# A change to a kernel

A Trainium2 kernel in Tile for eight cores. Each change is traced through the code before it is run; then its result is given, and at the end why.

## The inputs

From the reference program:

~~~python
kernel_name = 'mk_prb_d1_jaxref_r4_463ead'
~~~

The reference program's inputs, by name, type and shape, before any split over the cores:

~~~text
L0_attn_q: bfloat16 [8, 512, 256]
L0_attn_k: bfloat16 [1, 1024, 256]
L0_attn_v: bfloat16 [1, 1024, 256]
L0_attn_scale_factor: bfloat16 [1]
L0_attn_dropout_p: bfloat16 [1]
L0_ffn_Wfc_s: bfloat16 [256, 1024]
L0_ffn_bfc_s: bfloat16 [1024]
L0_ffn_Wproj_s: bfloat16 [1024, 256]
L0_ffn_bproj_s: bfloat16 [256]
L0_ffn_Wr: bfloat16 [256, 8]
L0_ffn_Wfc: bfloat16 [8, 256, 1024]
L0_ffn_bfc: bfloat16 [8, 1024]
L0_ffn_Wproj: bfloat16 [8, 1024, 256]
L0_ffn_bproj: bfloat16 [8, 256]
~~~

## The kernel

This version passes the check below.

~~~python
import concourse.bass as bass
from concourse import mybir
from concourse.libnrt import PhysicalAddress, get_dma_mask_from_physical, logical_to_physical_core_id
from concourse.masks import make_identity
BF = mybir.dt.bfloat16
F32 = mybir.dt.float32
I32 = mybir.dt.int32
U32 = mybir.dt.uint32
ACT = mybir.ActivationFunctionType
ALU = mybir.AluOpType
AX = mybir.AxisListType
P, T, D, S, HID, NE = 128, 4, 256, 1024, 1024, 8
NH = HID // P
ROWS = 512
CBS = (40, 40, 40, 28, 20, 12, 8, 0)
CB = max(CBS)
C = P + CB
OV = ROWS - P
BOOST = (16384.0, 8192.0)
SYNC = mybir.DependencyInfo(mybir.DependencyClass.Sync, mybir.DependencyReason.DATA)
def input_shard_spec():
    return {"L0_attn_q": (("core_a", "core_b", "hbm"), None, None)}
def kernel(tc, ins, outs):
    nc = tc.nc
    out = outs[0]
    q, k, v = ins["L0_attn_q"], ins["L0_attn_k"], ins["L0_attn_v"]
    xs = nc.dram_tensor("xs_disp", [NE * ROWS, D], BF)
    ys = nc.dram_tensor("ys_disp", [NE * ROWS, D], BF)
    xsv = xs[:, :].rearrange("(g r) d -> g r d", g=NE // 2)
    ysv = ys[:, :].rearrange("(g r) d -> g r d", g=NE // 2)
    def rows_a(v, g):
        return v[g, 0:2 * P].rearrange("(r s) d -> r s d", s=2)
    def rows_b(v, g):
        return v[g, 2 * P:2 * P + 2 * CBS[2 * g]]
    with (
        tc.sbuf_pool(name="cst", bufs=1) as cst,
        tc.sbuf_pool(name="wk", bufs=2) as wk,
        tc.psum_pool(name="ps", bufs=2) as ps,
    ):
        def bank(shape, dt, name, tag):
            return ps.tile(shape, dt, name=name, tag=tag)
        def after(dma, inst):
            tc.add_manual_dep(dma.ins, inst.ins.name, SYNC, reason="keeps the DMA queues short while rows are dispatched")
        with tc.manual_schedule():
            x = cst.tile([P, T, D], BF, name="x")
            qv = q[0].rearrange("(t p) d -> p t d", p=P)
            nc.sync.dma_start(out=x[:, 0:2, :], in_=qv[:, 0:2, :])
            nc.scalar.dma_start(out=x[:, 2:4, :], in_=qv[:, 2:4, :])
            wr = cst.tile([P, 2, NE], BF, name="wr")
            nc.scalar.dma_start(out=wr[:], in_=ins["L0_ffn_Wr"].rearrange("(c p) e -> p c e", p=P))
            wfs = cst.tile([P, 2, HID], BF, name="wfs")
            nc.sync.dma_start(out=wfs[:], in_=ins["L0_ffn_Wfc_s"].rearrange("(c p) h -> p c h", p=P))
            wf = [cst.tile([P, 2, HID], BF, name=f"wf{e}") for e in range(NE)]
            wp = [cst.tile([P, NH, D], BF, name=f"wp{e}") for e in range(NE)]
            def src(w, e):
                return w[e] if e < 2 else w[bass.ds(at[e], 1)].rearrange("o a b -> (o a) b")
            def load_wf(e):
                return nc.sync.dma_start(out=wf[e][:], in_=src(ins["L0_ffn_Wfc"], e).rearrange("(c p) h -> p c h", p=P))
            def load_wp(e):
                return nc.sync.dma_start(out=wp[e][:], in_=src(ins["L0_ffn_Wproj"], e).rearrange("(h p) d -> p h d", p=P))
            load_wf(0)
            zero = cst.tile([P, 3 * D], BF, name="zero")
            nc.vector.memset(zero[:], 0.0)
            wt = cst.tile([P, 512], BF, name="wt")
            nc.vector.memset(wt[:], 0.0)
            bfr = cst.tile([72, P], BF, name="bfr")
            nc.sync.dma_start(out=bfr[0:64, :], in_=ins["L0_ffn_bfc"].rearrange("e (h p) -> (e h) p", p=P))
            nc.sync.dma_start(out=bfr[64:72, :], in_=ins["L0_ffn_bfc_s"].rearrange("(h p) -> h p", p=P))
            bp9 = cst.tile([P, D], BF, name="bp9")
            nc.gpsimd.memset(bp9[:], 0.0)
            ksb = cst.tile([P, 8, D], BF, name="ksb")
            wps = cst.tile([P, NH, D], BF, name="wps")
            vsb = cst.tile([P, 8, D], BF, name="vsb")
            nc.sync.dma_start(out=wps[:], in_=ins["L0_ffn_Wproj_s"].rearrange("(h p) d -> p h d", p=P))
            nc.sync.dma_start(out=xsv[1:, 0:2 * C].rearrange("g (p i) d -> p g (i d)", i=3),
                              in_=zero[0:2 * C // 3].unsqueeze(1).broadcast_to([2 * C // 3, NE // 2 - 1, 3 * D]))
            nc.sync.dma_start(out=ksb[:], in_=k[0].rearrange("(j p) d -> p j d", p=P))
            load_wp(0)
            load_wf(1)
            load_wp(1)
            ident = cst.tile([P, P], BF, name="ident")
            make_identity(nc, ident[:])
            onesf = cst.tile([1, P], F32, name="onesf")
            nc.vector.memset(onesf[:], 1.0)
            epst = cst.tile([P, 1], F32, name="epst")
            nc.vector.memset(epst[:], 1e-5)
            warm = cst.tile([P, 1], F32, name="warm")
            nc.scalar.activation(warm[:], epst[:], ACT.Sqrt, bias=epst[:])
            ones = cst.tile([P, P], BF, name="ones")
            nc.vector.memset(ones[:], 1.0)
            neg1 = cst.tile([P, P], BF, name="neg1")
            nc.vector.memset(neg1[:], -1.0)
            upper = cst.tile([P, P], BF, name="upper")
            nc.gpsimd.memset(upper[:], 1.0)
            nc.gpsimd.affine_select(out=upper[:], in_=upper[:], pattern=[[1, P]], compare_op=ALU.is_gt,
                                    fill=0.0, base=0, channel_multiplier=-1)
            eio = cst.tile([P, NE], F32, name="eio")
            nc.gpsimd.iota(eio[:], pattern=[[1, NE]], base=0, channel_multiplier=0, allow_small_or_imprecise_dtypes=True)
            ekey = cst.tile([P, NE], F32, name="ekey")
            nc.gpsimd.iota(ekey[:], pattern=[[1, NE]], base=0, channel_multiplier=0, allow_small_or_imprecise_dtypes=True)
            nc.gpsimd.tensor_scalar(out=ekey[:], in0=ekey[:], scalar1=1.0 / 16, scalar2=None, op0=ALU.mult)
            for e in range(2):
                nc.gpsimd.memset(ekey[:, e:e + 1], BOOST[e])
            sio = cst.tile([P, C], BF, name="sio")
            nc.gpsimd.iota(sio[:], pattern=[[1, C]], base=1, channel_multiplier=0, allow_small_or_imprecise_dtypes=True)
            g9 = cst.tile([P, T, P], BF, name="g9")
            nc.gpsimd.memset(g9[:], 0.0)
            nc.gpsimd.memset(g9[:, :, 8:9], 1.0)
            nc.gpsimd.dma_start(out=bp9[0:8, :], in_=ins["L0_ffn_bproj"][:, :])
            nc.gpsimd.dma_start(out=bp9[8:9, :], in_=ins["L0_ffn_bproj_s"][:].unsqueeze(0))
            warm_ps = bank([P, 512], F32, "warm_ps", "s")
            def heat(n):
                for i in range(n):
                    nc.tensor.matmul(warm_ps[:], lhsT=wt[:, 0:P], rhs=wt[:], start=True, stop=True)
            heat(5)
            st = cst.tile([P, T, 6], F32, name="st")
            mv = cst.tile([P, T, 2], F32, name="mv")
            nr = cst.tile([P, T, 2], F32, name="nr")
            for t in range(T + 1):
                if t < T:
                    nc.vector.bn_stats(out=st[:, t, :], in_=x[:, t, :])
                if t > 0:
                    nc.vector.bn_aggr(out=mv[:, t - 1, :], in_=st[:, t - 1, :])
            sd = cst.tile([P, T], F32, name="sd")
            xT = cst.tile([P, T, 2, P], BF, name="xT")
            for g in range(2):
                pt = bank([P, 4, P], BF, "xT_ps", "tr")
                for i in range(4):
                    t, c = 2 * g + i // 2, i % 2
                    nc.tensor.transpose(pt[:, i, :], x[:, t, c * P:(c + 1) * P], ident[:])
                if g:
                    nc.scalar.activation(sd[:], mv[:, :, 1], ACT.Sqrt, bias=epst[:])
                nc.scalar.copy(xT[:, 2 * g:2 * g + 2].rearrange("p t c n -> p (t c) n"), pt[:])
            heat(2)
            rt_ps = bank([P, T + 1, NE], F32, "rt_ps", "y")
            lg_ps, cs_ps = rt_ps[:, 0:T], rt_ps[:, T]
            for c in range(2):
                nc.tensor.matmul(cs_ps, lhsT=neg1[:], rhs=wr[:, c, :], start=(c == 0), stop=(c == 1))
            for t in range(T):
                for c in range(2):
                    nc.tensor.matmul(lg_ps[:, t, :], lhsT=xT[:, t, c, :], rhs=wr[:, c, :], start=(c == 0), stop=(c == 1))
            heat(1)
            nc.scalar.activation(warm[:], epst[:], ACT.Gelu_apprx_tanh)
            mcs = cst.tile([P, T, NE], F32, name="mcs")
            lg = cst.tile([P, T, NE], F32, name="lg")
            nc.vector.reciprocal(nr[:, :, 0], sd[:])
            nc.vector.scalar_tensor_tensor(out=nr[:, :, 1], in0=mv[:, :, 0], scalar=-1.0, in1=nr[:, :, 0],
                                           op0=ALU.mult, op1=ALU.mult)
            xn = [cst.tile([P, D], BF, name=f"xn{t}") for t in range(T)]
            for t in range(T):
                (nc.gpsimd if t == 3 else nc.vector).tensor_scalar(out=xn[t][:], in0=x[:, t, :], scalar1=nr[:, t, 0:1], scalar2=nr[:, t, 1:2],
                                        op0=ALU.mult, op1=ALU.add)
            nc.vector.tensor_tensor(out=mcs[:], in0=mv[:, :, 0:1].broadcast_to([P, T, NE]),
                                    in1=cs_ps.unsqueeze(1).broadcast_to([P, T, NE]), op=ALU.mult)
            nc.vector.tensor_tensor(out=lg[:], in0=lg_ps, in1=mcs[:], op=ALU.add)
            xnT = cst.tile([P, 2, T * P], BF, name="xnT")
            pts = [bank([P, T * P], BF, "xnT_ps", "tr") for c in range(2)]
            for t in range(T):
                for c in range(2):
                    nc.tensor.transpose(pts[c][:, t * P:(t + 1) * P], xn[t][:, c * P:(c + 1) * P], ident[:])
            mx = cst.tile([P, T, 8], F32, name="mx")
            ix = cst.tile([P, T, 8], U32, name="ix")
            nc.vector.tensor_copy(xnT[:, 0, :], pts[0][:])
            nc.scalar.copy(xnT[:, 1, :], pts[1][:])
            for t in range(T):
                nc.vector.max(mx[:, t, :], lg[:, t, :])
            mm = cst.tile([P, T, NE], BF, name="mm")
            nc.vector.tensor_tensor(out=mm[:], in0=lg[:], in1=mx[:, :, 1:2].broadcast_to([P, T, NE]), op=ALU.is_ge)
            bf_ps = bank([P, 72], BF, "bf_ps", "s")
            nc.tensor.transpose(bf_ps[:], bfr[:], ident[0:72, 0:72])
            bfc = cst.tile([P, 72], F32, name="bfc")
            nc.vector.tensor_copy(bfc[:], bf_ps[:])
            for t in range(T):
                nc.vector.max_index(ix[:, t, :], mx[:, t, :], lg[:, t, :])
            ixf = cst.tile([P, T, 2], F32, name="ixf")
            nc.vector.tensor_copy(ixf[:], ix[:, :, 0:2])
            m12 = cst.tile([P, 2, T, NE], F32, name="m12")
            eiob = eio[:].unsqueeze(1).broadcast_to([P, T, NE])
            for j in range(2):
                nc.vector.tensor_tensor(out=m12[:, j], in0=eiob, in1=ixf[:, :, j:j + 1].broadcast_to([P, T, NE]), op=ALU.is_equal)
            gd = cst.tile([P, T], F32, name="gd")
            nc.vector.tensor_tensor(out=gd[:], in0=mx[:, :, 0], in1=mx[:, :, 1], op=ALU.subtract)
            nc.vector.tensor_tensor(out=gd[:], in0=gd[:], in1=nr[:, :, 0], op=ALU.mult)
            kx_ps = bank([P, 16], F32, "kx_ps", "y")
            xt_ps, bc_ps = kx_ps[:, 0:8], kx_ps[:, 8:16]
            for j in range(8):
                nc.tensor.matmul(xt_ps[:, j:j + 1], lhsT=x[0:1, j // 2, (j % 2) * P:(j % 2 + 1) * P], rhs=ones[0:1, 0:1],
                                 start=True, stop=True)
            nc.tensor.matmul(bc_ps, lhsT=onesf[:], rhs=nr[0:1, :, :].rearrange("p t s -> p (t s)"), start=True, stop=True)
            hsh = cst.tile([P, NH, T * P], BF, name="hsh")
            last = [None]
            def shared1(h):
                h_ps = bank([P, T * P], F32, "hsh_ps", "hs"[h % 2])
                for c in range(2):
                    nc.tensor.matmul(h_ps[:], lhsT=wfs[:, c, h * P:(h + 1) * P], rhs=xnT[:, c, :], start=(c == 0), stop=(c == 1))
                last[0] = nc.scalar.activation(hsh[:, h, :], h_ps[:], ACT.Gelu_apprx_tanh, bias=bfc[:, 64 + h:65 + h])
            shared1(0)
            rk_ps = bank([P, T, NE], F32, "rk_ps", "y")
            n_ps = bank([P, NE], F32, "n_ps", "tr")
            for i in range(T):
                nc.tensor.matmul(n_ps[:], lhsT=ones[:], rhs=mm[:, i, :], start=(i == 0), stop=(i == T - 1))
            for t in range(T):
                nc.tensor.matmul(rk_ps[:, t, :], lhsT=upper[:], rhs=mm[:, t, :], start=True, stop=(t == 0))
                for i in range(t):
                    nc.tensor.matmul(rk_ps[:, t, :], lhsT=ones[:], rhs=mm[:, i, :], start=False, stop=(i == t - 1))
            for h in range(1, 4):
                shared1(h)
            key = cst.tile([P, NE], F32, name="key")
            nc.vector.tensor_tensor(out=key[:], in0=n_ps[:], in1=ekey[:], op=ALU.add)
            rkm = cst.tile([P, T, NE], F32, name="rkm")
            nc.vector.scalar_tensor_tensor(out=rkm[:], in0=rk_ps[:, 0:T], scalar=1.0, in1=mm[:], op0=ALU.add, op1=ALU.mult)
            sel = cst.tile([P, T, 2 * C], BF, name="sel")
            def onehot(i):
                t, s = divmod(i, 2)
                nc.vector.tensor_scalar(out=sel[:, t, s * C:(s + 1) * C], in0=sio[:],
                                        scalar1=rkm[:, t, s:s + 1], scalar2=None, op0=ALU.is_equal)
            big = cst.tile([P, NE, NE], F32, name="big")
            nc.vector.tensor_tensor(out=big[:], in0=key[:].unsqueeze(1).broadcast_to([P, NE, NE]),
                                    in1=key[:].unsqueeze(2).broadcast_to([P, NE, NE]), op=ALU.is_gt)
            top = cst.tile([P, 8], F32, name="top")
            order = cst.tile([P, 8], U32, name="order")
            nc.vector.max(top[:], key[:])
            posn = cst.tile([P, NE], I32, name="posn")
            with nc.allow_low_precision(reason="a sum of eight zeros and ones, exact in int32"):
                nc.vector.tensor_reduce(out=posn[:], in_=big[:], axis=AX.X, op=ALU.add)
            nc.vector.max_index(order[:], top[:], key[:])
            region = cst.tile([P, NE], I32, name="region")
            ebase = cst.tile([P, NE], I32, name="ebase")
            nc.vector.tensor_scalar(out=region[:], in0=posn[:], scalar1=1, scalar2=(2 * ROWS).bit_length() - 1,
                                    op0=ALU.arith_shift_right, op1=ALU.arith_shift_left)
            onehot(0)
            nc.vector.scalar_tensor_tensor(out=ebase[:], in0=posn[:], scalar=1, in1=region[:], op0=ALU.bitwise_and, op1=ALU.bitwise_or)
            onehot(1)
            pos = cst.tile([P, T, NE], F32, name="pos")
            nc.vector.scalar_tensor_tensor(out=pos[:], in0=rk_ps[:], scalar=2.0, in1=ebase[:].unsqueeze(1).broadcast_to([P, T, NE]),
                                           op0=ALU.mult, op1=ALU.add)
            onehot(2)
            slf = cst.tile([P, 2, T], F32, name="slf")
            tmp = cst.tile([P, 2, T, NE], F32, name="tmp")
            nc.vector.tensor_tensor(out=tmp[:], in0=m12[:], in1=pos[:].unsqueeze(1).broadcast_to([P, 2, T, NE]), op=ALU.mult)
            onehot(3)
            nc.vector.tensor_reduce(out=slf[:], in_=tmp[:], axis=AX.X, op=ALU.add)
            onehot(4)
            sli = cst.tile([P, 2, T], I32, name="sli")
            nc.vector.tensor_copy(sli[:], slf[:])
            for i in range(5, 8):
                onehot(i)
            scat = []
            flag = cst.tile([P, 2], F32, name="flag")
            sent = []
            for t in range(T):
                for j in range(2):
                    i = nc.gpsimd.indirect_dma_start(out=xs[:, :], out_offset=bass.IndirectOffsetOnAxis(ap=sli[:, j, t:t + 1], axis=0),
                                                     in_=xn[t][:], in_offset=None)
                    for o in scat:
                        tc.declare_no_dep(i.ins, o.ins, reason="distinct slot rows")
                    scat.append(i)
                    if len(scat) in (5, 8):
                        sent.append(nc.gpsimd.memset(flag[:, len(sent):len(sent) + 1], 0.0))
            for h in range(4, 6):
                shared1(h)
            caps = cst.tile([P, NE], F32, name="caps")
            for p in range(NE):
                nc.vector.memset(caps[:, p:p + 1], P + CBS[p] + 0.5 + (BOOST[p] if p < 2 else 0.0))
            gs = cst.tile([P, T, 2], F32, name="gs")
            gt = cst.tile([P, T], F32, name="gt")
            nc.scalar.activation(gt[:], gd[:], ACT.Tanh, scale=0.5)
            for h in range(6, NH):
                shared1(h)
            at = [nc.values_load(order[0:1, p:p + 1], engines=[mybir.EngineType.SP], min_val=0, max_val=NE - 1) if p > 1 else p
                  for p in range(NE)]
            after(load_wf(2), last[0])
            for hf in range(2):
                r = slice(hf * NH // 2, (hf + 1) * NH // 2)
                after(nc.sync.dma_start(out=wp[2][:, r, :], in_=src(ins["L0_ffn_Wproj"], 2).rearrange("(h p) d -> p h d", p=P)[:, r, :]), sent[hf])
            xa = cst.tile([P, NE, D], BF, name="xa")
            xb = cst.tile([2 * CB, NE // 2, D], BF, name="xb")
            def load_xs(g):
                nc.sync.dma_start(out=xa[:, 2 * g:2 * g + 2, :], in_=rows_a(xsv, g))
                nc.sync.dma_start(out=xb[0:2 * CBS[2 * g], g, :], in_=rows_b(xsv, g))
            load_xs(1)
            load_wf(3)
            load_xs(2)
            load_wp(3)
            load_wf(4)
            load_xs(3)
            load_wp(4)
            for e in range(5, NE):
                load_wf(e)
                load_wp(e)
            nc.sync.dma_start(out=vsb[:], in_=v[0].rearrange("(j p) d -> p j d", p=P))
            nc.vector.tensor_scalar(out=gs[:, :, 0], in0=gt[:], scalar1=0.5, scalar2=0.5, op0=ALU.mult, op1=ALU.add)
            nc.vector.tensor_scalar(out=gs[:, :, 1], in0=gt[:], scalar1=-0.5, scalar2=0.5, op0=ALU.mult, op1=ALU.add)
            dg = cst.tile([P, T, 2, P], BF, name="dg")
            gm = cst.tile([P, 2, T, NE], F32, name="gm")
            for j in range(2):
                nc.vector.tensor_tensor(out=gm[:, j], in0=m12[:, j], in1=gs[:, :, j:j + 1].broadcast_to([P, T, NE]), op=ALU.mult)
            nc.vector.tensor_tensor(out=g9[:, :, 0:8], in0=gm[:, 0], in1=gm[:, 1], op=ALU.add)
            ks = cst.tile([P, 8, D], BF, name="ks")
            kT = cst.tile([P, 2, S], BF, name="kT")
            def kscale(j):
                nc.vector.tensor_scalar(out=ks[:, j, :], in0=ksb[:, j, :], scalar1=scl[:, j // 2, j % 2:j % 2 + 1], scalar2=None,
                                        op0=ALU.mult)
            def ktrans(i):
                hf, c = divmod(i, 2)
                pt = bank([P, 512], BF, "kT_ps", "tr")
                for j in range(4):
                    nc.tensor.transpose(pt[:, j * P:(j + 1) * P], ks[:, 4 * hf + j, c * P:(c + 1) * P], ident[:])
                nc.vector.tensor_copy(kT[:, c, hf * 512:(hf + 1) * 512], pt[:])
            att = {}
            def qk(t, hf):
                if hf == 0:
                    att[t] = []
                s_ps = bank([P, 512], F32, "s_ps", "hs"[t % 2])
                for c in range(2):
                    nc.tensor.matmul(s_ps[:], lhsT=xnT[:, c, t * P:(t + 1) * P],
                                     rhs=kT[:, c, hf * 512:(hf + 1) * 512], start=(c == 0), stop=(c == 1))
                att[t].append(s_ps)
            def smax(t):
                nm2 = wk.tile([P, 2], F32, name="nm2")
                for hf in range(2):
                    nc.vector.tensor_reduce(out=nm2[:, hf:hf + 1], in_=att[t][hf][:], axis=AX.X, op=ALU.max, negate=True)
                nmax = wk.tile([P, 1], F32, name="nmax")
                nc.vector.tensor_tensor(out=nmax[:], in0=nm2[:, 0:1], in1=nm2[:, 1:2], op=ALU.min)
                att[t].append(nmax)
            def sexp(t):
                s0, s1, nmax = att[t]
                pr = wk.tile([P, S], BF, name="pr")
                den2 = wk.tile([P, 2], F32, name="den2")
                for hf in range(2):
                    nc.scalar.activation(pr[:, hf * 512:(hf + 1) * 512], (s0, s1)[hf][:], ACT.Exp, bias=nmax[:],
                                         accum_out=den2[:, hf:hf + 1])
                att[t] = (pr, den2)
            def tp(t):
                pr, den2 = att[t]
                pT = []
                for hf in range(2):
                    pT.append(wk.tile([P, 512], BF, name=f"pT{hf}"))
                    pt = bank([P, 512], BF, "pT_ps", ("tr", "y")[hf])
                    for j in range(4):
                        nc.tensor.transpose(pt[:, j * P:(j + 1) * P], pr[:, (4 * hf + j) * P:(4 * hf + j + 1) * P], ident[:])
                    (nc.scalar.copy if (t, hf) in ((1, 0), (3, 1)) else nc.vector.tensor_copy)(pT[hf][:], pt[:])
                rden = wk.tile([P, 1], F32, name="rden")
                nc.vector.tensor_tensor(out=rden[:], in0=den2[:, 0:1], in1=den2[:, 1:2], op=ALU.add)
                nc.vector.reciprocal(rden[:], rden[:])
                att[t] = (pT, rden)
            pre = [cst.tile([P, D], F32, name=f"pre{t}") for t in range(T)]
            base = [cst.tile([P, D], F32, name=f"base{t}") for t in range(T)]
            gs2 = cst.tile([P, T, 2], F32, name="gs2")
            sli2 = cst.tile([P, 2, T], I32, name="sli2")
            def by_expert():
                w = cst.tile([P, T], F32, name="w")
                dif = cst.tile([P, 2, T], F32, name="dif")
                sl2 = cst.tile([P, 2, T], F32, name="sl2")
                at12 = cst.tile([P, 2, T], F32, name="at12")
                nc.vector.tensor_tensor(out=tmp[:], in0=m12[:], in1=posn[:].unsqueeze(1).unsqueeze(1).broadcast_to([P, 2, T, NE]), op=ALU.mult)
                nc.vector.tensor_reduce(out=at12[:], in_=tmp[:], axis=AX.X, op=ALU.add)
                nc.vector.tensor_tensor(out=w[:], in0=at12[:, 0], in1=at12[:, 1], op=ALU.is_gt)
                nc.vector.tensor_tensor(out=dif[:, 0], in0=slf[:, 1], in1=slf[:, 0], op=ALU.subtract)
                nc.vector.tensor_tensor(out=dif[:, 1], in0=gs[:, :, 1], in1=gs[:, :, 0], op=ALU.subtract)
                nc.vector.tensor_tensor(out=dif[:], in0=dif[:], in1=w[:].unsqueeze(1).broadcast_to([P, 2, T]), op=ALU.mult)
                for j in range(2):
                    op = (ALU.add, ALU.subtract)[j]
                    nc.vector.tensor_tensor(out=sl2[:, j], in0=slf[:, j], in1=dif[:, 0], op=op)
                    nc.vector.tensor_tensor(out=gs2[:, :, j], in0=gs[:, :, j], in1=dif[:, 1], op=op)
                nc.vector.tensor_copy(sli2[:], sl2[:])
            def diag(t):
                for j in range(2):
                    nc.vector.tensor_scalar(out=dg[:, t, j, :], in0=ident[:], scalar1=gs2[:, t, j:j + 1], scalar2=None, op0=ALU.mult)
            def pv(t, dst, acc):
                pT, rden = att[t]
                o_ps = bank([P, D], F32, "o_ps", "tr")
                for j in range(8):
                    nc.tensor.matmul(o_ps[:], lhsT=pT[j // 4][:, j % 4 * P:(j % 4 + 1) * P], rhs=vsb[:, j, :], start=(j == 0), stop=(j == 7))
                nc.vector.scalar_tensor_tensor(out=dst[:], in0=o_ps[:], scalar=rden[:], in1=acc, op0=ALU.mult, op1=ALU.add)
            gT = cst.tile([P, T * P], BF, name="gT")
            fps = {}
            def shared2(t, lo=0, hi=NH + 1):
                if lo == 0:
                    fps[t] = bank([P, D], F32, "f_ps", "y")
                for h in range(lo, hi):
                    if h < NH:
                        a, b = hsh[:, h, t * P:(t + 1) * P], wps[:, h, :]
                    else:
                        a, b = gT[:, t * P:(t + 1) * P], bp9[:]
                    nc.tensor.matmul(fps[t][:], lhsT=a, rhs=b, start=(h == 0), stop=(h == NH))
                if hi == NH + 1:
                    nc.vector.tensor_tensor(out=base[t][:], in0=fps[t][:], in1=x[:, t, :], op=ALU.add)
            def addrows(t):
                fps[t] = bank([P, D], F32, "f_ps", "yhsh"[t])
                for j in range(2):
                    nc.tensor.matmul(fps[t][:], lhsT=dg[:, t, j, :], rhs=gat[t][j][:], start=(j == 0), stop=(j == 1))
            def dispatch0():
                xe[0] = wk.tile([P, 2, 2 * C], BF, name="xe")
                for c in range(2):
                    pt = bank([P, 2 * C], F32, "xd_ps", "tr")
                    for t in range(T):
                        nc.tensor.matmul(pt[:], lhsT=xn[t][:, c * P:(c + 1) * P], rhs=sel[:, t, :], start=(t == 0), stop=(t == T - 1))
                    (nc.vector.tensor_copy, nc.scalar.copy)[c](xe[0][:, c, :], pt[:])
            xe, hs, yt, yps, y_of = {}, {}, {}, {}, {}
            dispatch0()
            bc = cst.tile([P, T, 2], F32, name="bc")
            nc.vector.tensor_copy(bc[:].rearrange("p t s -> p (t s)"), bc_ps)
            scl = cst.tile([P, T, 2], F32, name="scl")
            nc.vector.tensor_tensor(out=scl[:], in0=xt_ps.rearrange("p (t c) -> p t c", c=2),
                                    in1=bc[:, :, 0:1].broadcast_to([P, T, 2]), op=ALU.mult)
            nc.vector.tensor_tensor(out=scl[:], in0=scl[:], in1=bc[:, :, 1:2].broadcast_to([P, T, 2]), op=ALU.add)
            gT_ps = bank([P, T * P], BF, "gT_ps", "y")
            for t in range(T):
                nc.tensor.transpose(gT_ps[:, t * P:(t + 1) * P], g9[:, t, :], ident[:])
            nc.vector.tensor_copy(gT[:], gT_ps[:])
            def xpose(g):
                pt = bank([P, 2, 2 * C], BF, "xe_ps", "tr")
                cb = CBS[2 * g]
                for c in range(2):
                    for s in range(2):
                        nc.tensor.transpose(pt[:, c, s * P:(s + 1) * P], xa[:, 2 * g + s, c * P:(c + 1) * P], ident[:])
                    nc.tensor.transpose(pt[:, c, 2 * P:2 * P + 2 * cb], xb[0:2 * cb, g, c * P:(c + 1) * P], ident[0:2 * cb, 0:2 * cb])
                xe[g] = wk.tile([P, 2, 2 * C], BF, name="xe")
                xv = xe[g][:].rearrange("p c (s n) -> p c s n", s=2)
                for s in range(2):
                    nc.vector.tensor_copy(xv[:, :, s, 0:P], pt[:, :, s * P:(s + 1) * P])
                    m = CBS[2 * g + s]
                    if m:
                        nc.vector.tensor_copy(xv[:, :, s, P:P + m], pt[:, :, 2 * P:2 * P + 2 * m].rearrange("p c (r s) -> p c r s", s=2)[:, :, :, s])
            bfq = cst.tile([P, NE - 2, NH], F32, name="bfq")
            def bias_order():
                oq = cst.tile([P, NE - 2, NE], F32, name="oq")
                nc.vector.tensor_tensor(out=oq[:], in0=posn[:].unsqueeze(1).broadcast_to([P, NE - 2, NE]),
                                        in1=eio[:, 2:].unsqueeze(2).broadcast_to([P, NE - 2, NE]), op=ALU.is_equal)
                bq = cst.tile([P, NE - 2, NH, NE], F32, name="bq")
                nc.vector.tensor_tensor(out=bq[:], in0=bfc[:, 0:64].rearrange("p (e h) -> p h e", h=NH).unsqueeze(1).broadcast_to([P, NE - 2, NH, NE]),
                                        in1=oq[:].unsqueeze(2).broadcast_to([P, NE - 2, NH, NE]), op=ALU.mult)
                nc.vector.tensor_reduce(out=bfq[:], in_=bq[:], axis=AX.X, op=ALU.add)
            def mm1(e, h):
                g, s = divmod(e, 2)
                if h == 0:
                    hs[e] = wk.tile([P, NH, C], BF, name="hs")
                h_ps = bank([P, C], F32, "h_ps", ("h", "tr" if e == NE - 1 else "s")[h // 2 % 2])
                m = P + CBS[e]
                for c in range(2):
                    nc.tensor.matmul(h_ps[:, 0:m], lhsT=wf[e][:, c, h * P:(h + 1) * P], rhs=xe[g][:, c, s * C:s * C + m],
                                     start=(c == 0), stop=(c == 1))
                nc.scalar.activation(hs[e][:, h, 0:m], h_ps[:, 0:m], ACT.Gelu_apprx_tanh,
                                     bias=bfc[:, e * 8 + h:e * 8 + h + 1] if e < 2 else bfq[:, e - 2, h:h + 1])
            plan = [(range(0, 6), ()), (range(6, 12), ()), (range(12, 16), ()),
                    ((), (0, 1)), ((), (2, 3)), ((), (4, 5)), ((), (6,)), ((), (7,))]
            plan_6 = [((), ()), ((), ()), (range(16), ()), ((), range(8)), ((), ()), ((), ()), ((), ()), ((), ())]
            plan_last = [((), (0, 1)), ((), (2, 3)), ((), (4,)), ((), (5,)), ((), (6,)), ((), (7,)), ((), ()), ((), ())]
            gat = [[cst.tile([P, D], BF, name=f"gat{t}{j}") for j in range(2)] for t in range(T)]
            early = []
            def gather(t, j):
                return nc.gpsimd.indirect_dma_start(out=gat[t][j][:], out_offset=None, in_=ys[:, :],
                                                    in_offset=bass.IndirectOffsetOnAxis(ap=sli2[:, j, t:t + 1], axis=0))
            def store(dst, src):
                i = nc.sync.dma_start(out=dst, in_=src)
                for o in early:
                    tc.declare_no_dep(i.ins, o.ins, reason="rows of other experts")
            def mm2(e, i):
                g, s = divmod(e, 2)
                m, mg = CBS[e], CBS[2 * g]
                alone = g == NE // 2 - 1
                if i == 0:
                    yps[e] = [None, None]
                    if m and (s == 0 or alone):
                        yt[g] = wk.tile([P, 2, 2 * CB], BF, name="yt")
                        if CBS[2 * g + 1] < mg and not alone:
                            nc.gpsimd.memset(yt[g][:], 0.0)
                b, a = {NE - 1: plan_last, NE - 2: plan_6}.get(e, plan)[i]
                if b and yps[e][0] is None:
                    yps[e][0] = bank([P, 2, CB], F32, "yb_ps", "y")
                if a and yps[e][1] is None:
                    yps[e][1] = bank([P, D], F32, "ya_ps", "y")
                for n in b:
                    c, h = divmod(n, NH)
                    nc.tensor.matmul(yps[e][0][:, c, 0:m], lhsT=wp[e][:, h, c * P:(c + 1) * P], rhs=hs[e][:, h, P:P + m],
                                     start=(h == 0), stop=(h == NH - 1))
                for h in a:
                    nc.tensor.matmul(yps[e][1][:], lhsT=hs[e][:, h, 0:P], rhs=wp[e][:, h, :], start=(h == 0), stop=(h == NH - 1))
                if b and b[-1] == 15 and alone:
                    nc.vector.tensor_copy(yt[g][:, :, 0:m], yps[e][0][:, :, 0:m])
                elif b and b[-1] == 15:
                    nc.vector.tensor_copy(yt[g][:, :, 0:2 * m].rearrange("p c (r s) -> p c r s", s=2)[:, :, :, s], yps[e][0][:, :, 0:m])
                if 7 in a:
                    ya = wk.tile([P, D], BF, name="ya", bufs=8)
                    nc.vector.tensor_copy(ya[:], yps[e][1][:])
                    store(rows_a(ysv, g)[:, s, :], ya[:])
                if i == (3 if e == NE - 2 else 6) and m and (s or alone):
                    n = m if alone else 2 * mg
                    yr_ps = bank([n, D], BF, "yr_ps", "tr")
                    for c in range(2):
                        nc.tensor.transpose(yr_ps[:, c * P:(c + 1) * P], yt[g][:, c, 0:n], ident[:])
                    yb = wk.tile([2 * CB, D], BF, name="yb", bufs=4)
                    nc.vector.tensor_copy(yb[0:n], yr_ps[:])
                    dst = rows_b(ysv, g)
                    if alone:
                        dst = dst.rearrange("(r s) d -> r s d", s=2)[:, s, :]
                    store(dst, yb[0:n])
            novi = cst.tile([P, 1], I32, name="novi")
            late = cst.tile([P, 8], U32, name="late")
            def overflow(n):
                oio = cst.tile([P, OV], F32, name="oio")
                nc.gpsimd.iota(oio[:], pattern=[[1, OV]], base=P + 1, channel_multiplier=0, allow_small_or_imprecise_dtypes=True)
                yov = ys[:, :].rearrange("(g r s) d -> g s r d", s=2, r=ROWS)
                with tc.For_i(0, n) as i:
                    p = nc.values_load(late[0:1, bass.ds(i, 1)], min_val=0, max_val=NE - 1)
                    e = nc.values_load(order[0:1, bass.ds(p, 1)], min_val=0, max_val=NE - 1)
                    wfo = wk.tile([P, 2, HID], BF, name="wfo", bufs=1)
                    nc.sync.dma_start(out=wfo[:], in_=ins["L0_ffn_Wfc"][bass.ds(e, 1)].rearrange("o (c p) h -> p (o c) h", p=P))
                    wpo = wk.tile([P, NH, D], BF, name="wpo", bufs=1)
                    nc.sync.dma_start(out=wpo[:], in_=ins["L0_ffn_Wproj"][bass.ds(e, 1)].rearrange("o (h p) d -> p (o h) d", p=P))
                    bo = wk.tile([P, NH], F32, name="bo", bufs=1)
                    nc.vector.tensor_copy(bo[:], bfc[:, bass.ds(e * 8, NH)])
                    ro = wk.tile([P, T, 1], F32, name="ro", bufs=1)
                    nc.vector.tensor_copy(ro[:], rkm[:, :, bass.ds(e, 1)])
                    so = wk.tile([P, T, OV], BF, name="so", bufs=1)
                    for t in range(T):
                        nc.vector.tensor_scalar(out=so[:, t, :], in0=oio[:], scalar1=ro[:, t, :], scalar2=None, op0=ALU.is_equal)
                    xo = wk.tile([P, 2, OV], BF, name="xo", bufs=1)
                    for c in range(2):
                        pt = bank([P, OV], F32, "xo_ps", "tr")
                        for t in range(T):
                            nc.tensor.matmul(pt[:], lhsT=xn[t][:, c * P:(c + 1) * P], rhs=so[:, t, :], start=(t == 0), stop=(t == T - 1))
                        nc.vector.tensor_copy(xo[:, c, :], pt[:])
                    ho = wk.tile([P, NH, OV], BF, name="ho", bufs=1)
                    for h in range(NH):
                        h_ps = bank([P, OV], F32, "ho_ps", "hs"[h % 2])
                        for c in range(2):
                            nc.tensor.matmul(h_ps[:], lhsT=wfo[:, c, h * P:(h + 1) * P], rhs=xo[:, c, :], start=(c == 0), stop=(c == 1))
                        nc.scalar.activation(ho[:, h, :], h_ps[:], ACT.Gelu_apprx_tanh, bias=bo[:, h:h + 1])
                    for lo in range(0, OV, P):
                        m = min(P, OV - lo)
                        y_ps = bank([P, D], F32, "yo_ps", "tr")
                        for h in range(NH):
                            nc.tensor.matmul(y_ps[0:m, :], lhsT=ho[:, h, lo:lo + m], rhs=wpo[:, h, :], start=(h == 0), stop=(h == NH - 1))
                        yo = wk.tile([P, D], BF, name="yo")
                        nc.vector.tensor_copy(yo[0:m, :], y_ps[0:m, :])
                        nc.sync.dma_start(out=yov[bass.ds(p // 2, 1), bass.ds(p % 2, 1), P + lo:P + lo + m, :].rearrange("o a r d -> (o a r) d"), in_=yo[0:m, :])
            def overflowing():
                ov = cst.tile([P, 8], F32, name="ov")
                nc.vector.tensor_tensor(out=ov[:], in0=top[:], in1=caps[:], op=ALU.is_gt)
                nov = cst.tile([P, 1], F32, name="nov")
                nc.vector.tensor_reduce(out=nov[:], in_=ov[:], axis=AX.X, op=ALU.add)
                nc.vector.scalar_tensor_tensor(out=ov[:], in0=eio[:], scalar=1.0, in1=ov[:], op0=ALU.add, op1=ALU.mult)
                otop = cst.tile([P, 8], F32, name="otop")
                nc.vector.max(otop[:], ov[:])
                nc.vector.max_index(late[:], otop[:], ov[:])
                nc.vector.tensor_copy(novi[:], nov[:])
            for e in range(NE + 1):
                if e == 0:
                    shared2(0, 0, 2)
                if e == 2:
                    for i in range(3):
                        mm2(1, i)
                for i in range(8):
                    if e < NE:
                        mm1(e, i)
                    if e > 0 and (e != 2 or i > 2):
                        mm2(e - 1, i)
                    if i == 4 and e in (3, 5):
                        xpose((e + 1) // 2)
                    if e == 0:
                        kscale(i)
                        if i > 1:
                            shared2(0, i, i + 1)
                    if e == 1 and i < T:
                        ktrans(i)
                    if e == 1 and i == T:
                        overflowing()
                    if e == 3 and i == 0:
                        by_expert()
                    if e == 4 and i < T:
                        diag(i)
                if e == NE - 1:
                    early += [gather(0, 0), gather(1, 0)]
                if e == 0:
                    shared2(0, NH)
                if e == 1:
                    qk(0, 0)
                    qk(0, 1)
                    smax(0)
                    sexp(0)
                    bias_order()
                    shared2(1)
                    n = nc.values_load(novi[0:1, 0:1], min_val=0, max_val=NE)
                    with tc.If(n > 0):
                        overflow(n)
                    shared2(2)
                    xpose(1)
                    tp(0)
            for t, j in ((0, 1), (1, 1), (2, 0), (2, 1), (3, 0), (3, 1)):
                gather(t, j)
            fin = [cst.tile([P, D], BF, name=f"fin{t}") for t in range(T)]
            every = [cst.tile([P, 8, D], BF, name=f"every{t}") for t in range(T)]
            def finish(t):
                nc.vector.tensor_tensor(out=fin[t][:], in0=pre[t][:], in1=fps[t][:], op=ALU.add)
            qk(1, 0)
            qk(1, 1)
            smax(1)
            sexp(1)
            qk(2, 0)
            qk(2, 1)
            smax(2)
            pv(0, pre[0], base[0][:])
            shared2(3, 0, 4)
            qk(3, 0)
            qk(3, 1)
            smax(3)
            tp(1)
            sexp(2)
            shared2(3, 4)
            pv(1, pre[1], base[1][:])
            addrows(0)
            finish(0)
            tp(2)
            sexp(3)
            addrows(1)
            finish(1)
            pv(2, pre[2], base[2][:])
            tp(3)
            addrows(2)
            finish(2)
            addrows(3)
            nc.vector.tensor_tensor(out=pre[3][:], in0=fps[3][:], in1=base[3][:], op=ALU.add)
            pv(3, fin[3], pre[3][:])
        ov = out.rearrange("r (t p) d -> t p r d", p=P)
        with tc.collective(replica_groups=[list(range(8))], shared_outs=[e[:] for e in every], sems=T) as cc:
            for arm in tc.SwitchCoreId([mybir.EngineType.Pool, mybir.EngineType.SP], n=128):
                me = arm.logical % 8
                if me:
                    tgt = logical_to_physical_core_id(arm.logical - me, arm.node_id_4)
                    pa = PhysicalAddress.from_phys(tgt, node_id=arm.node_id_4)
                    mask = get_dma_mask_from_physical(int(arm) % 128, tgt)
                    for t in range(T):
                        cc.remote_dma(every[t][:, me, :], fin[t][:], remote_sem=cc.sems[t], pid=pa.pnc,
                                      routing_id=pa.rid, dma_engine_mask=mask)
                else:
                    cc.wait_entry_barrier(synchronizes=[e[:] for e in every])
                    src = [logical_to_physical_core_id(arm.logical + s, arm.node_id_4) for s in range(1, 8)]
                    inc = sum(bin(get_dma_mask_from_physical(s, int(arm) % 128)).count("1") for s in src)
                    for t in range(T):
                        nc.sync.dma_start(out=ov[t][:, 0, :], in_=fin[t][:])
                        cc.wait_inc(cc.sems[t], inc, acquire=[every[t][:]])
                        nc.sync.dma_start(out=ov[t][:, 1:8, :], in_=every[t][:, 1:8, :])
~~~

## The check

Each version is built for the chip and then run in the instruction-level simulator with its race detector on. The run must end, and the outputs must be finite and agree with the reference within bounds. A version can fail by a data race, a semaphore race, a deadlock, NaN or inf, wrong values, a read of memory that it has not written, or a refusal by the build. The simulator fills memory that was never written with NaN and refuses most reads of bytes that still belong to an earlier tile. Tile gives a tile its slot at its first write; tiles of one tag take their slots in the order in which the code first writes them, while other ready work may be reordered; a deadlock over slots is found when the kernel is built.

## Change 1, to the kernel above

~~~diff
--- before.py
+++ after.py
@@ -58,14 +58,14 @@
                 return nc.sync.dma_start(out=wf[e][:], in_=src(ins["L0_ffn_Wfc"], e).rearrange("(c p) h -> p c h", p=P))
             def load_wp(e):
                 return nc.sync.dma_start(out=wp[e][:], in_=src(ins["L0_ffn_Wproj"], e).rearrange("(h p) d -> p h d", p=P))
+            bfr = cst.tile([72, P], BF, name="bfr")
+            nc.sync.dma_start(out=bfr[0:64, :], in_=ins["L0_ffn_bfc"].rearrange("e (h p) -> (e h) p", p=P))
+            nc.sync.dma_start(out=bfr[64:72, :], in_=ins["L0_ffn_bfc_s"].rearrange("(h p) -> h p", p=P))
             load_wf(0)
             zero = cst.tile([P, 3 * D], BF, name="zero")
             nc.vector.memset(zero[:], 0.0)
             wt = cst.tile([P, 512], BF, name="wt")
             nc.vector.memset(wt[:], 0.0)
-            bfr = cst.tile([72, P], BF, name="bfr")
-            nc.sync.dma_start(out=bfr[0:64, :], in_=ins["L0_ffn_bfc"].rearrange("e (h p) -> (e h) p", p=P))
-            nc.sync.dma_start(out=bfr[64:72, :], in_=ins["L0_ffn_bfc_s"].rearrange("(h p) -> h p", p=P))
             bp9 = cst.tile([P, D], BF, name="bp9")
             nc.gpsimd.memset(bp9[:], 0.0)
             ksb = cst.tile([P, 8, D], BF, name="ksb")
@@ -85,7 +85,7 @@
             epst = cst.tile([P, 1], F32, name="epst")
             nc.vector.memset(epst[:], 1e-5)
             warm = cst.tile([P, 1], F32, name="warm")
-            nc.scalar.activation(warm[:], epst[:], ACT.Sqrt, bias=epst[:])
+            nc.scalar.activation(warm[:], epst[:], ACT.Gelu_apprx_tanh)
             ones = cst.tile([P, P], BF, name="ones")
             nc.vector.memset(ones[:], 1.0)
             neg1 = cst.tile([P, P], BF, name="neg1")
@@ -104,32 +104,50 @@
             sio = cst.tile([P, C], BF, name="sio")
             nc.gpsimd.iota(sio[:], pattern=[[1, C]], base=1, channel_multiplier=0, allow_small_or_imprecise_dtypes=True)
             g9 = cst.tile([P, T, P], BF, name="g9")
-            nc.gpsimd.memset(g9[:], 0.0)
-            nc.gpsimd.memset(g9[:, :, 8:9], 1.0)
-            nc.gpsimd.dma_start(out=bp9[0:8, :], in_=ins["L0_ffn_bproj"][:, :])
-            nc.gpsimd.dma_start(out=bp9[8:9, :], in_=ins["L0_ffn_bproj_s"][:].unsqueeze(0))
             warm_ps = bank([P, 512], F32, "warm_ps", "s")
             def heat(n):
                 for i in range(n):
                     nc.tensor.matmul(warm_ps[:], lhsT=wt[:, 0:P], rhs=wt[:], start=True, stop=True)
-            heat(5)
+            heat(4)
             st = cst.tile([P, T, 6], F32, name="st")
             mv = cst.tile([P, T, 2], F32, name="mv")
             nr = cst.tile([P, T, 2], F32, name="nr")
-            for t in range(T + 1):
-                if t < T:
-                    nc.vector.bn_stats(out=st[:, t, :], in_=x[:, t, :])
-                if t > 0:
-                    nc.vector.bn_aggr(out=mv[:, t - 1, :], in_=st[:, t - 1, :])
-            sd = cst.tile([P, T], F32, name="sd")
+            xn = [cst.tile([P, D], BF, name=f"xn{t}") for t in range(T)]
+            def stats(t):
+                nc.vector.bn_stats(out=st[:, t, :], in_=x[:, t, :])
+            def aggr(t):
+                nc.vector.bn_aggr(out=mv[:, t, :], in_=st[:, t, :])
+            def rstd(r):
+                nc.gpsimd.tensor_scalar(out=nr[:, r, 0], in0=mv[:, r, 1], scalar1=1e-5, scalar2=-0.5, op0=ALU.add, op1=ALU.pow)
+            def shift(r):
+                nc.vector.scalar_tensor_tensor(out=nr[:, r, 1], in0=mv[:, r, 0], scalar=-1.0, in1=nr[:, r, 0],
+                                               op0=ALU.mult, op1=ALU.mult)
+            def norm(t):
+                if t == 2:
+                    nc.scalar.activation(xn[t][:], x[:, t, :], ACT.Identity, scale=nr[:, t, 0:1], bias=nr[:, t, 1:2])
+                else:
+                    (nc.gpsimd if t == 3 else nc.vector).tensor_scalar(out=xn[t][:], in0=x[:, t, :], scalar1=nr[:, t, 0:1],
+                                                                       scalar2=nr[:, t, 1:2], op0=ALU.mult, op1=ALU.add)
+            stats(0)
+            stats(1)
+            aggr(0)
+            aggr(1)
+            rstd(slice(0, 2))
+            stats(2)
+            stats(3)
+            aggr(2)
+            aggr(3)
+            rstd(slice(2, 4))
+            shift(slice(0, 2))
+            norm(0)
+            shift(slice(2, 4))
+            norm(1)
             xT = cst.tile([P, T, 2, P], BF, name="xT")
             for g in range(2):
                 pt = bank([P, 4, P], BF, "xT_ps", "tr")
                 for i in range(4):
                     t, c = 2 * g + i // 2, i % 2
                     nc.tensor.transpose(pt[:, i, :], x[:, t, c * P:(c + 1) * P], ident[:])
-                if g:
-                    nc.scalar.activation(sd[:], mv[:, :, 1], ACT.Sqrt, bias=epst[:])
                 nc.scalar.copy(xT[:, 2 * g:2 * g + 2].rearrange("p t c n -> p (t c) n"), pt[:])
             heat(2)
             rt_ps = bank([P, T + 1, NE], F32, "rt_ps", "y")
@@ -139,17 +157,14 @@
             for t in range(T):
                 for c in range(2):
                     nc.tensor.matmul(lg_ps[:, t, :], lhsT=xT[:, t, c, :], rhs=wr[:, c, :], start=(c == 0), stop=(c == 1))
-            heat(1)
-            nc.scalar.activation(warm[:], epst[:], ACT.Gelu_apprx_tanh)
+            norm(2)
+            norm(3)
+            nc.gpsimd.memset(g9[:], 0.0)
+            nc.gpsimd.memset(g9[:, :, 8:9], 1.0)
+            nc.gpsimd.dma_start(out=bp9[0:8, :], in_=ins["L0_ffn_bproj"][:, :])
+            nc.gpsimd.dma_start(out=bp9[8:9, :], in_=ins["L0_ffn_bproj_s"][:].unsqueeze(0))
             mcs = cst.tile([P, T, NE], F32, name="mcs")
             lg = cst.tile([P, T, NE], F32, name="lg")
-            nc.vector.reciprocal(nr[:, :, 0], sd[:])
-            nc.vector.scalar_tensor_tensor(out=nr[:, :, 1], in0=mv[:, :, 0], scalar=-1.0, in1=nr[:, :, 0],
-                                           op0=ALU.mult, op1=ALU.mult)
-            xn = [cst.tile([P, D], BF, name=f"xn{t}") for t in range(T)]
-            for t in range(T):
-                (nc.gpsimd if t == 3 else nc.vector).tensor_scalar(out=xn[t][:], in0=x[:, t, :], scalar1=nr[:, t, 0:1], scalar2=nr[:, t, 1:2],
-                                        op0=ALU.mult, op1=ALU.add)
             nc.vector.tensor_tensor(out=mcs[:], in0=mv[:, :, 0:1].broadcast_to([P, T, NE]),
                                     in1=cs_ps.unsqueeze(1).broadcast_to([P, T, NE]), op=ALU.mult)
             nc.vector.tensor_tensor(out=lg[:], in0=lg_ps, in1=mcs[:], op=ALU.add)
@@ -166,10 +181,7 @@
                 nc.vector.max(mx[:, t, :], lg[:, t, :])
             mm = cst.tile([P, T, NE], BF, name="mm")
             nc.vector.tensor_tensor(out=mm[:], in0=lg[:], in1=mx[:, :, 1:2].broadcast_to([P, T, NE]), op=ALU.is_ge)
-            bf_ps = bank([P, 72], BF, "bf_ps", "s")
-            nc.tensor.transpose(bf_ps[:], bfr[:], ident[0:72, 0:72])
             bfc = cst.tile([P, 72], F32, name="bfc")
-            nc.vector.tensor_copy(bfc[:], bf_ps[:])
             for t in range(T):
                 nc.vector.max_index(ix[:, t, :], mx[:, t, :], lg[:, t, :])
             ixf = cst.tile([P, T, 2], F32, name="ixf")
@@ -181,12 +193,6 @@
             gd = cst.tile([P, T], F32, name="gd")
             nc.vector.tensor_tensor(out=gd[:], in0=mx[:, :, 0], in1=mx[:, :, 1], op=ALU.subtract)
             nc.vector.tensor_tensor(out=gd[:], in0=gd[:], in1=nr[:, :, 0], op=ALU.mult)
-            kx_ps = bank([P, 16], F32, "kx_ps", "y")
-            xt_ps, bc_ps = kx_ps[:, 0:8], kx_ps[:, 8:16]
-            for j in range(8):
-                nc.tensor.matmul(xt_ps[:, j:j + 1], lhsT=x[0:1, j // 2, (j % 2) * P:(j % 2 + 1) * P], rhs=ones[0:1, 0:1],
-                                 start=True, stop=True)
-            nc.tensor.matmul(bc_ps, lhsT=onesf[:], rhs=nr[0:1, :, :].rearrange("p t s -> p (t s)"), start=True, stop=True)
             hsh = cst.tile([P, NH, T * P], BF, name="hsh")
             last = [None]
             def shared1(h):
@@ -194,6 +200,9 @@
                 for c in range(2):
                     nc.tensor.matmul(h_ps[:], lhsT=wfs[:, c, h * P:(h + 1) * P], rhs=xnT[:, c, :], start=(c == 0), stop=(c == 1))
                 last[0] = nc.scalar.activation(hsh[:, h, :], h_ps[:], ACT.Gelu_apprx_tanh, bias=bfc[:, 64 + h:65 + h])
+            bf_ps = bank([P, 72], BF, "bf_ps", "s")
+            nc.tensor.transpose(bf_ps[:], bfr[:], ident[0:72, 0:72])
+            nc.vector.tensor_copy(bfc[:], bf_ps[:])
             shared1(0)
             rk_ps = bank([P, T, NE], F32, "rk_ps", "y")
             n_ps = bank([P, NE], F32, "n_ps", "tr")
@@ -205,6 +214,12 @@
                     nc.tensor.matmul(rk_ps[:, t, :], lhsT=ones[:], rhs=mm[:, i, :], start=False, stop=(i == t - 1))
             for h in range(1, 4):
                 shared1(h)
+            kx_ps = bank([P, 16], F32, "kx_ps", "y")
+            xt_ps, bc_ps = kx_ps[:, 0:8], kx_ps[:, 8:16]
+            for j in range(8):
+                nc.tensor.matmul(xt_ps[:, j:j + 1], lhsT=x[0:1, j // 2, (j % 2) * P:(j % 2 + 1) * P], rhs=ones[0:1, 0:1],
+                                 start=True, stop=True)
+            nc.tensor.matmul(bc_ps, lhsT=onesf[:], rhs=nr[0:1, :, :].rearrange("p t s -> p (t s)"), start=True, stop=True)
             key = cst.tile([P, NE], F32, name="key")
             nc.vector.tensor_tensor(out=key[:], in0=n_ps[:], in1=ekey[:], op=ALU.add)
             rkm = cst.tile([P, T, NE], F32, name="rkm")
~~~

### Trace

1. The diff in order.
   - `bfr` and its two sync DMAs move ahead of `load_wf(0)`.
   - The warm activation becomes `Gelu_apprx_tanh` without a bias.
   - The `g9` memsets and both `bp9` DMAs leave their early place on the Pool queue.
   - `heat(5)` becomes `heat(4)` (tag "s").
   - The statistics loop becomes `stats`, `aggr`, `rstd`, `shift` and `norm`. `sd` disappears and the `xn` tiles are made earlier.
   - The Sqrt between the `xT` copies goes away.
   - `heat(1)`, the later Gelu warm-up, the reciprocal and the old `xn` loop go away. `norm(2)`, `norm(3)`, the `g9` memsets and the `bp9` DMAs come in there.
   - `bf_ps` (tag "s") and the `bfc` copy move to just before `shared1(0)`.
   - `kx_ps` (tag "y") and its nine matmuls move to after `shared1(3)`.

2. `bfr`. The DMAs write partitions 0 to 63 and 64 to 71, so all 72 are covered. The only reader is `nc.tensor.transpose(bf_ps[:], bfr[:], ident[0:72, 0:72])`, after both. Neither `src(...)` nor `at` is involved in these loads. `at` is a late name used only for e >= 2, and `load_wf(0)` takes `w[e]`, so nothing changes there.

3. The warm-up. `nc.scalar.activation(warm[:], epst[:], ACT.Gelu_apprx_tanh)` reads `epst`, which the memset two lines earlier wrote, and `warm` is read by nobody. Are table loads still right without the later Gelu? The Trainium skill's ScalarE page says that the compiler back end puts a load before an activation that needs one, and that cheap functions are filler in every set. Later activations are copies, Identity, Gelu, Tanh and Exp. No Sqrt remains, so dropping its table is harmless.

4. Is anything left reading `sd`? Its readers were the Sqrt's own output line and `nc.vector.reciprocal(nr[:, :, 0], sd[:])`, both removed. `nr` is next read by `shift`, by `norm`, by `gd`, and by the `bc_ps` matmul. All entries need a writer: `rstd(slice(0, 2))` and `rstd(slice(2, 4))` fill `nr[:, 0:4, 0]`; the two `shift` calls fill `nr[:, 0:4, 1]`. Eight of eight columns are written.

5. Order of the statistics by hand. DVE: bn_stats 0 and 1, aggr 0 and 1, bn_stats 2 and 3, aggr 2 and 3, shift(0:2), norm(0), shift(2:4), norm(1). Pool: rstd(0:2) after aggr 1, rstd(2:4) after aggr 3. DVE's first wait on Pool is shift(0:2), after every aggr has been issued. Pool's waits point only at those aggr instructions. No cycle exists even if dependencies on `nr` and `mv` are tracked per tile, because each edge goes backwards in written order. `norm(2)` (ScalarE) and `norm(3)` (Pool) come after shift(2:4). The accesses carry Tile's semaphores; no `declare_no_dep` names them.

6. Are the new operands legal? `rstd` on Pool has SBUF `mv[:, r, 1]` of [128, 2] F32 with step 2, an SBUF output of the same shape, and two immediates; no PSUM is touched. The ops are add then pow: (var + 1e-5)^-0.5, the same value as the reciprocal of Sqrt(var + 1e-5). The variance is non-negative, so the base is at least about 1e-5 and no NaN or inf follows. The Trainium skill does not list pow for GpSimd, so this is a residual doubt about the build; nothing printed forbids it.

7. `norm(2)`: `activation(xn[t][:], x[:, t, :], ACT.Identity, scale=nr[:, t, 0:1], bias=nr[:, t, 1:2])`. Both operands are [128, 1] F32 in SBUF. The ScalarE page gives `func(scale * in + bias)` with per-partition pointers, so the result is x*rstd - mean*rstd, as on the other engines, with one rounding fewer before BF16. `x[:, 2, :]` comes from the scalar-queue DMA. This affects values by about one BF16 step at most.

8. Do routing decisions change? `lg` is formed from `lg_ps` and `mcs`, which use x, `wr` and the mean only. `mv` still comes from bn_aggr. Hence `mm`, `ix`, ranks and slots are unchanged; only `gd` uses `nr`, within rounding.

9. The `xn` readers. The `xnT` transposes loop over t = 0 to 3 after `norm(2)` and `norm(3)`, so each `xn[t]` has been written. Scatters and `dispatch0` come later still. `xn` names are made once; the old list comprehension was removed, so no duplicate tile exists and space shrinks by `sd`.

10. Pool moves. `bp9` is zeroed early by `nc.gpsimd.memset(bp9[:], 0.0)`; the two DMAs then write rows 0 to 8 later. The first reader is `shared2(0, NH)`, after both. `g9` gets both memsets before `nc.vector.tensor_tensor(out=g9[:, :, 0:8], ...)`, and its ones column 8 is not overwritten. Its transposes come after. Could the later DMAs stall the scatters? They precede them on the same queue and wait only on the memset and finish.

11. Tag "s", two banks: `warm_ps`, `bf_ps`, then `hsh_ps` for h = 1, 3, and so on. The first-write order is the same as before. `heat(2)` is now the last use of `warm_ps`, before `bf_ps`. `hsh_ps` h=1 takes the warm bank, free by then; h=3 takes the `bf_ps` bank after the DVE copy into `bfc`. That copy sits on DVE behind `gd`, whose inputs are `mx` and `nr`, with no wait on `shared1`. `shared1(0)` reads `bfc[:, 64:65]` after the copy. Closed.

12. Tag "y", two banks. Before: rt, kx, rk, gT, f. Now: rt bank 0, rk bank 1, kx bank 0, gT bank 1, f bank 0.
    - kx needs rt free: its readers `mcs` and `lg` are DVE work that `mm` already depends on, and rk's matmuls on PE wait on `mm`.
    - gT needs rk free: its readers `rkm` and `pos` are on DVE before `dispatch0`; they do not wait on PE work after kx.
    - f needs kx free: its readers are the `bc` copy and first `scl` op, on DVE before the gT copy and before `shared2(0, 0, 2)` in the code.
    The chain closes with no cycle.

13. Could a start flag in kx spoil data? Each kx matmul has `start=True, stop=True` in its own columns 0 to 7 or 8 to 15. The PSUM page says that a start clears bits and not data, so earlier columns keep their results. The `bc_ps` matmul reads `nr[0:1]`, all eight values written. DVE reads the bank only after all nine, by Tile's dependencies, so no bank conflict follows.

14. Tag "tr": `xT_ps` twice, `xnT_ps` twice, `n_ps`, `xd_ps` twice, in unchanged order. The first `xT_ps` copy on ScalarE is no longer separated from the second by a Sqrt that waited on `mv`, which only removes a wait. `last[0]` still holds the h=7 activation when `after(load_wf(2), last[0])` runs.

15. Weighing. No race, cycle, unwritten read or value error follows. The riskiest new access is Pool's write of `nr[:, r, 0]` with `pow`, read by DVE, ScalarE, Pool and PE; full coverage by the two `rstd` and two `shift` calls, with Tile's semaphores, closes it. What remains is only whether the build takes pow on that engine. The forecast is a pass.

Verdict before the run: it passes the check (chance of passing: 88 in 100).

### Result

The version was refused by the build.

~~~text
AssertionError: tensor_scalar on nc.gpsimd: op0=add and op1=pow must each be one of bypass, add, subtract, mult, max, min, is_equal, is_gt, is_ge, is_le, is_lt, the Pool engine's TENSOR_SCALAR op set (neuron-cc: NCC_IXCG966 "Instruction engine check failed (Pool)"; a bit-vector op pair is a Vector-engine-only form there, NCC_IBIR766). not_equal and the bit-vector ops run on nc.vector.tensor_scalar; divide, pow, mod and abs_max on neither engine's tensor_scalar
~~~

## Trying a fix

The message refuses a `tensor_scalar` on `nc.gpsimd` with op0=add and op1=pow: `pow` is outside the Pool engine's listed op set. Change 1 wrote one such instruction, in `rstd`, called for `slice(0, 2)` and `slice(2, 4)`; the build stops at the first. Step 6 left exactly this open as a doubt. Moving the line to `nc.vector` would not help, since the message says that `pow` runs on neither engine's `tensor_scalar`. No other printed line uses `pow`. A repair has to supply 1/sqrt(var + 1e-5) in `nr[:, r, 0]` before each `shift`. The kernel's former pair does so: a Sqrt activation with `epst` as bias, then `nc.vector.reciprocal`. Placing it inside `rstd` keeps the split statistics and every move.

~~~diff
--- before.py
+++ after.py
@@ -119,5 +119,6 @@
                 nc.vector.bn_aggr(out=mv[:, t, :], in_=st[:, t, :])
             def rstd(r):
-                nc.gpsimd.tensor_scalar(out=nr[:, r, 0], in0=mv[:, r, 1], scalar1=1e-5, scalar2=-0.5, op0=ALU.add, op1=ALU.pow)
+                nc.scalar.activation(nr[:, r, 0], mv[:, r, 1], ACT.Sqrt, bias=epst[:])
+                nc.vector.reciprocal(nr[:, r, 0], nr[:, r, 0])
             def shift(r):
                 nc.vector.scalar_tensor_tensor(out=nr[:, r, 1], in0=mv[:, r, 0], scalar=-1.0, in1=nr[:, r, 0],
~~~

Both instructions were in the passing version, and an in-place reciprocal is already used on `rden`. Each Sqrt waits only for the preceding `aggr` calls and the early `epst` memset; each reciprocal waits only for its Sqrt, so every edge points backwards and no cycle forms. No tile or PSUM slot is added. Sqrt needs its table again, which the build loads by itself. The remaining risk is a fault the refusal hid, such as `norm(2)` on ScalarE or the reordered `kx_ps`; both look sound. Chance of passing: 91 in 100.

The patched version passed the check.

The run confirms the patched version as a whole, under the check and not on a chip: the refusal is gone, and `norm(2)` and the moved `kx_ps` raised no fault behind it. The patch cures the fault. "every move" is too wide: `rstd` leaves Pool, and a Sqrt returns to ScalarE. DVE now waits for ScalarE before `stats(2)`; the first reciprocal could stand later, before `shift(slice(0, 2))`.

## Why change 1 failed

The deciding rule is the build's own and comes from its message: each op of a Pool `tensor_scalar` has to be in that engine's op set, whatever the values and the order of events. Before the change the lines were protected because the root was a Sqrt activation on ScalarE and the inverse a VectorE `reciprocal`, so no `tensor_scalar` carried a power.

On a chip. The build refuses this version, so no program exists and nothing reaches a chip.

The trace in hindsight. Step 6 was on the deciding line, named the doubt, and closed it with "nothing printed forbids it". That took silence as permission; step 15 then ranked the doubt as what remains and still forecast a pass. The printed code gave a warning: the first kernel computed this value with a ScalarE Sqrt and `nc.vector.reciprocal`, and its Pool `tensor_scalar` ops were mult and add, so pow was new on that engine. The arithmetic check in step 6, that the base is positive, settled values and not legality.

Step 5's order, with `rstd` on Pool, was never run; the patched version passed with a different one, in which DVE waits for ScalarE twice. Step 3's "No Sqrt remains" holds for the refused version and not for the patched one. Step 7 said "one rounding fewer before BF16": the ScalarE page gives a single-rounding multiply-add, but how many roundings the other engines' mult and add make was never established. The run shows only that the values stay within bounds. Step 4 counted the Sqrt line among the readers of `sd`; that line wrote `sd`, and the reciprocal was its only reader, so the conclusion that no reader is left still holds. The patched version's pass agrees with steps 10 to 14 on the Pool moves and the tags: no second fault showed there.

To carry over. When a change moves arithmetic into a `tensor_scalar` on the Pool engine, check each of op0 and op1 against that engine's op set: one op outside it, such as pow, is enough for the build to refuse the instruction. For divide, pow, mod and abs_max a move to VectorE's `tensor_scalar` does not help, since the message rules them out there too. Where the set is not at hand, an op not seen there before is an open question, and silence does not settle it.
